# A change to a kernel

A Trainium2 kernel in raw Bass. Each change is traced through the code before it is run; then its result is given, and at the end why.

## The inputs

From the reference program:

~~~python
kernel_name = 'mk_gnn_resnorm_d1_gnn_r8_9e3543'
~~~

The reference program's inputs, by name, type and shape:

~~~text
x: float32 [384, 1024]
src: int32 [6144]
dst: int32 [6144]
edge_type_5: int32 [6144]
L0_gnn_edge_type_weights: float32 [4]
L0_gnn_wq: float32 [1024, 1024]
L0_gnn_bq: float32 [1024]
L0_gnn_wk: float32 [1024, 1024]
L0_gnn_bk: float32 [1024]
L0_gnn_wv: float32 [1024, 1024]
L0_gnn_bv: float32 [1024]
L0_gnn_wiq: float32 [1024, 1024]
L0_gnn_biq: float32 [1024]
L0_gnn_wik: float32 [1024, 1024]
L0_gnn_bik: float32 [1024]
L0_gnn_wiv: float32 [1024, 1024]
L0_gnn_biv: float32 [1024]
L0_gnn_wo: float32 [1024, 1024]
L0_gnn_bo: float32 [1024]
~~~

## The kernel

This version passes the check below. Parts that the changes do not touch are left out, as marked.

~~~python
from contextlib import ExitStack
import concourse.bass as bass
import numpy as np
from concourse import mybir
F32 = mybir.dt.float32
F32R = mybir.dt.float32r
BF16 = mybir.dt.bfloat16
FP16 = mybir.dt.float16
I32 = mybir.dt.int32
ACT = mybir.ActivationFunctionType
ALU = mybir.AluOpType
AX_X = mybir.AxisListType.X
ds = bass.ds
P = 128
N = 384
NT = N // P
F = 1024
KT = F // P
HEADS = 16
D = F // HEADS
PAIRS = HEADS // 2
HALF = 512
ETYPES = 4
LN_EPS = 1e-5
E = 6144
CHUNKS = E // P
GC = 8
GROUPS = CHUNKS // GC
GE = GC * P
PACK = 8
DH = N // PACK
RING = 4
L1_TILES = 3 * KT
IV_TILE = L1_TILES
PAIR_TILE = IV_TILE + KT
WO_TILE = PAIR_TILE + 2 * PAIRS
TILES = WO_TILE + KT
LAST_TILES = TILES - RING
SCORE_PLACES = (3, 4, 5)
TRANSPOSES_FROM, VALUES_FROM = 2, 5
LEAD = 2
POOL_COLS = 832
FIRST_TILES, FIRST_COLS = LEAD + RING, 448
WARM_UP = 16
HALVES = (slice(0, HALF), slice(HALF, F))
V2_PIECES = [[(2 * n + h, HALVES[h]) for h in range(2)] for n in range(NT)]
OUT_PIECES = [[(6, HALVES[0]), (7, HALVES[1])], [(0, HALVES[0]), (1, HALVES[1])],
              [(2, HALVES[0]), (3, slice(HALF, F - HALF // 2)), (4, slice(F - HALF // 2, F))]]
NEG = -3.0e38
SCALE = 1.0 / 8.0
BITS = slice(0, DH)
CODES = slice(DH, 2 * DH)
def pool_cols(t):
    if isinstance(t, int) and t == 1:
        return slice(HALF, HALF + HALF // 2)
    return slice(0, FIRST_COLS if isinstance(t, int) and t < FIRST_TILES else POOL_COLS)
def gnn_layer(nc, x_t, x_rows, weights, bias_cols, bias_rows, edge_weights, edge_cols, edge_rows,
              key_rows, src_rows, out):
    with ExitStack() as ctx:
        def sb(name, shape, dt):
            return ctx.enter_context(nc.sbuf_tensor(name, shape, dt))
        def sem(name):
            return ctx.enter_context(nc.semaphore(name))
        x_hi, x_lo = sb("x_hi", [P, KT, N], F32R), sb("x_lo", [P, KT, N], F32R)
        att_hi, att_lo = x_hi, x_lo
        h_hi, h_lo = sb("h_hi", [P, L1_TILES, N], F32R), sb("h_lo", [P, L1_TILES, N], F32R)
        V0 = 2 * KT
        q_high, k_parts = h_hi[:, V0:V0 + 4, :], h_lo[:, V0:V0 + 4, :]
        q_low = h_hi[:, V0 + 7, :], h_lo[:, V0 + 7, :]
        pt_hi, pt_lo = h_hi[:, V0 + 4:V0 + 7, :], h_lo[:, V0 + 4:V0 + 7, :]
        w_raw = sb("w_raw", [P, RING, F], F32)
# ... lines 72 to 74 left out
        EVEN_HIGH, EVEN_LOW, ODD_LOW, ODD_HIGH, ZERO, ODD_AGAIN = range(6)
# ... lines 76 to 88 left out
        def w_part(t, s, cols):
            if isinstance(t, int) and t >= LAST_TILES:
                place = slice((t - LAST_TILES) * F + cols.start, (t - LAST_TILES) * F + cols.stop)
                return h_hi_flat[:, place], h_lo_flat[:, place]
            return w_hi[:, s, cols], w_lo[:, s, cols]
        def x_raw(k):
            return v2_flat[:, N * k:N * (k + 1)]
        v2_16 = v2_flat.bitcast(BF16)
        node_hot = v2_16[:, 0:NT * GE].rearrange("p (t e) -> p t e", t=NT)
# ... lines 98 to 135 left out
        bank = [ctx.enter_context(nc.psum_tensor(f"bank{i}", [P, HALF], F32)) for i in range(8)]
        acc = bank[6:8]
        score_bank = [bank[i] for i in (0, 1, 2, 3, 0, 1)]
        def pt_bank(a, g):
            if isinstance(a, int) and a == PAIRS - 1:
                return bank[(2, 3)[g % 2]]
            return bank[(0, 2, 3)[g % 3]]
        out_bank = [bank[i] for i in (4, 5)]
        gather_ps = bank[5][:, 0:GC * DH].rearrange("p (c d) -> p c d", c=GC)
        scatter_ps, last_scatter_ps = (b[:, 0:NT * 2 * DH].rearrange("p (t d) -> p t d", t=NT)
                                       for b in (bank[4], acc[1]))
        def v_pair(a):
            return v2[:, :, ds(a * P, P)].rearrange("p n (h d) -> p n h d", h=2)
        def v_slots(par, first, last):
            step = last - first
            return vp[:, par, :, :].rearrange("p n (z d) -> p n z d", z=6)[:, :, first:last + 1:step, :]
        raw_loaded = [sem(f"raw_loaded{s}") for s in range(RING)]
        x_loaded = [sem(f"x_loaded{s}") for s in range(KT)]
# ... lines 154 to 159 left out
        x_hi_done, x_lo_done = sem("x_hi_done"), sem("x_lo_done")
        w_hi_done, w_lo_dve, w_lo_pool = sem("w_hi_done"), sem("w_lo_dve"), sem("w_lo_pool")
        q_doubled = sem("q_doubled")
        first_half_hi, first_half_lo = sem("first_half_hi"), sem("first_half_lo")
# ... lines 164 to 184 left out
            sem(n) for n in ("y_ready", "var_ready", "std_ready", "rstd_ready", "out_act", "out_dve"))
        stored = sem("stored")
        dve_step = sem("dve_step")
        act_step = sem("act_step")
        pool_step = sem("pool_step")
        block = ctx.enter_context(nc.Block())
        @block.sync
        def _(sp):
            def first_tile(s):
                sp.dma_start(w_raw[:, s, :], weights[s, :, :]).then_inc(raw_loaded[s], 16)
            def load_tile(t, s):
                sp.wait_ge(w_hi_done, t - RING + 1)
                sp.wait_ge(w_lo_dve, t - RING + 1)
                sp.wait_ge(w_lo_pool, t - RING + 1)
                sp.dma_start(w_raw[:, s, :], weights[ds(t, 1), :, :].rearrange("a p n -> (a p) n"))\
                  .then_inc(raw_loaded[s], 16)
            def load_rows(g, slot):
                sp.dma_start(keyb[:, slot, :], key_rows[ds(g, 1), :].to_broadcast([P, GE]))\
                  .then_inc(rows_loaded, 16)
                sp.dma_start(srcb[:, slot, :], src_rows[ds(g, 1), :].to_broadcast([P, GE]))\
                  .then_inc(rows_loaded, 16)
            first_tile(0)
            for k in range(KT):
                sp.dma_start(x_raw(k), x_t[:, k, :]).then_inc(x_loaded[k], 16)
            first_tile(1)
            sp.dma_start(bcol[:, :], bias_cols).then_inc(small_loaded, 16)
            sp.dma_start(ew[:, :], edge_weights.to_broadcast([P, ETYPES])).then_inc(small_loaded, 16)
            sp.wait_ge(edge_prep, 1)
            sp.dma_start(key_rows.rearrange("g (c e) -> (g c) e", e=P), er_key[:, :]).then_inc(scratch_stored, 16)
            sp.dma_start(src_rows.rearrange("g (c e) -> (g c) e", e=P), er_src[:, :]).then_inc(scratch_stored, 16)
            first_tile(2)
            sp.wait_ge(scratch_stored, 32)
            load_rows(0, 0)
            first_tile(3)
            with sp.Fori(1, GROUPS) as g:
                for s in range(RING):
                    load_tile(RING * g + s, s)
                    if s == 1:
                        sp.wait_ge(rows_loaded, 32 * g)
                        sp.wait_ge(mov_ready, g)
                        load_rows(g, ds(g % 2, 1))
            sp.dma_start(row[:, :], bias_rows[0:1, :].to_broadcast([P, F])).then_inc(biv_loaded, 16)
            with sp.Fori(GROUPS, TILES // RING) as g:
                for s in range(RING):
                    load_tile(RING * g + s, s)
            for n in range(NT):
                for h, half in enumerate(HALVES):
                    if n < NT - 1:
                        sp.wait_ge(out_act, 2 * n + h + 1)
                    else:
                        sp.wait_ge((out_dve, out_act)[h], (1, 2 * n + 1)[h])
                    sp.dma_start(out[n * P:(n + 1) * P, half], res[:, n, half]).then_inc(stored, 16)
            sp.wait_ge(stored, 16 * 2 * NT)
        @block.gpsimd
        def _(pool):
# ... lines 240 to 246 left out
            nc.gpsimd.affine_select(out=ident[:, :], in_=ident[:, :], compare_op=ALU.not_equal, fill=1.0, base=0,
                                    pattern=[[1, P]], channel_multiplier=-1).then_inc(consts, 1)
            def low_part(t, s):
                pool.wait_ge(w_hi_done, t + 1)
                cols = pool_cols(t)
                hi, lo = w_part(t, s, cols)
                nc.gpsimd.tensor_tensor(lo, w_raw[:, s, cols], hi.bitcast(F32), ALU.subtract)\
                    .then_inc(w_lo_pool, 1)
            def v_low(a, par):
                pool.wait_ge(vp_hi_done, a + 1)
                highs, lows = v_slots(par, EVEN_HIGH, ODD_HIGH), v_slots(par, EVEN_LOW, ODD_LOW)
                for n in range(NT):
                    nc.gpsimd.tensor_tensor(lows[:, n, :, :], v_pair(a)[:, n, :, :],
                                            highs[:, n, :, :].bitcast(F32), ALU.subtract)
                nc.gpsimd.tensor_copy(v_slots(par, ODD_AGAIN - 1, ODD_AGAIN)[:, :, 1, :],
                                      highs[:, :, 1, :].bitcast(F32)).then_inc(vp_done, 1)
            def att_low(a):
                pool.wait_ge(att_hi_done, a + 1)
                nc.gpsimd.tensor_tensor(att_lo[:, ds(a, 1), :].rearrange("p a n -> p (a n)"), att_sum,
                                        att_hi[:, ds(a, 1), :].rearrange("p a n -> p (a n)").bitcast(F32),
                                        ALU.subtract).then_inc(att_lo_done, 1)
            for t in range(FIRST_TILES):
                low_part(t, t % RING)
            with pool.Fori(1, PAIR_TILE // RING) as g:
                for s in range(RING):
                    low_part(RING * g + (s + LEAD), (s + LEAD) % RING)
            def step(j, par):
                t = PAIR_TILE + 2 * j
                s0 = (2 * par + LEAD) % RING
                if not (isinstance(j, int) and j == 0):
                    v_low(j - 1, 1 - par)
                low_part(t + LEAD, s0)
                if not (isinstance(j, int) and j < 2):
                    att_low(j - 2)
                low_part(t + LEAD + 1, s0 + 1)
            step(0, 0)
            step(1, 1)
            pool.wait_ge(res_loaded, 16)
            pool.wait_ge(bo_loaded, 16)
            with pool.Fori(1, PAIRS // 2) as jj:
# ... lines 287 to 289 left out
                step(2 * jj + 1, 1)
            assert PAIRS // 2 - 1 == NT
            low_part(WO_TILE + 2, 2)
            v_low(PAIRS - 1, 1)
            low_part(WO_TILE + 3, 3)
            for i in range(RING):
                if i == 1:
                    att_low(PAIRS - 2)
                if i == RING - 1:
                    att_low(PAIRS - 1)
                low_part(LAST_TILES + i, i)
        @block.scalar
        def _(act):
# ... lines 303 to 306 left out
            def high_part(t, s, raws):
                act.wait_ge(raw_loaded[s], 16 * raws)
                nc.scalar.activation(w_part(t, s, slice(0, F))[0], w_raw[:, s, :], ACT.Copy).then_inc(w_hi_done, 1)
            def split(t, s, raws):
                act.wait_ge(tile_done, t - RING + 1)
                high_part(t, s, raws)
# ... lines 313 to 320 left out
            def group(g, first=False):
                for s in range(RING):
                    t = RING * g + s
                    late = first and s < LEAD
                    if not late:
                        high_part(t + LEAD, (s + LEAD) % RING, g + 1 + (s + LEAD) // RING)
                    act.wait_ge(tile_done, t + 1)
                    nc.scalar.activation(h_hi[:, ds(t, 1), :].rearrange("p a n -> p (a n)"), acc[s % 2][:, 0:N],
                                         ACT.Identity, bias=bcol[:, ds(t, 1)]).then_inc(acc_hi, 1)
                    if late:
                        high_part(t + LEAD, s + LEAD, 1)
                    if s == 1:
                        if first:
                            act.wait_ge(x_lo_done, KT)
                            act.wait_ge(consts_dve, 2)
                        else:
                            act.wait_ge(scattered, g)
                    if s in (1, 2):
                        for c in range(GC // 2 * (s - 1), GC // 2 * s):
                            ins = nc.scalar.activation(edge_hot[:, c, :], iota_h[:, :], ACT.Square,
                                                       bias=src_neg[:, ds(GC * g + c, 1)])
                        ins.then_inc(act_step, 1)
                    if s == 3:
                        for c in range(2):
                            act.wait_ge(act_step, 2 * g + 2)
                            part = edge_hot[:, GC // 2 * c:GC // 2 * (c + 1), :]
                            ins = nc.scalar.activation(part, part, ACT.Relu, bias=1.0, scale=-1.0)
                        ins.then_inc(edge_hot_ready, 1)
# ... lines 349 to 355 left out
            nc.scalar.activation(ew_ln[:, :], ew_exp[:, :], ACT.Ln, bias=1.0).then_inc(softplus_ln, 1)
            for t in range(IV_TILE, PAIR_TILE):
                split(t + LEAD, (t + LEAD) % RING, (t + LEAD) // RING + 1)
            def evacuate(t, u, slot, which):
                act.wait_ge(tile_done, t + 1)
                for h in range(2):
                    here = slice(h * D, (h + 1) * D)
                    ins = nc.scalar.activation((q_high, k_parts)[which][here, 2 * slot + h, :],
                                               acc[which][here, 0:N], ACT.Identity, bias=bcol[here, ds(u, 1)])
                ins.then_inc(acc_hi, 1)
            def double(par, h):
                here, there = slice(h * D, (h + 1) * D), slice((1 - h) * D, (2 - h) * D)
                nc.scalar.activation(q_high[there, 2 * par + h, :], q_high[here, 2 * par + h, :].bitcast(F32),
                                     ACT.Copy).then_inc(q_doubled, 1)
            def att_half_out(a, h):
                pe_groups = 2 * NT * a + (NT + NT * h)
                act.wait_ge(pv_done, pe_groups)
                here, there = slice(h * D, (h + 1) * D), slice((1 - h) * D, (2 - h) * D)
                nc.scalar.activation(att_half[here, :], out_bank[h][there, 0:N], ACT.Copy).then_inc(half_done, 1)
            def att_high(a):
                act.wait_ge(sum_done, 2 * a + 2)
                nc.scalar.activation(att_hi[:, ds(a, 1), :].rearrange("p a n -> p (a n)"), att_sum,
                                     ACT.Copy).then_inc(att_hi_done, 1)
            def v_high(a, par):
                nc.scalar.activation(v_slots(par, EVEN_HIGH, ODD_HIGH), v_pair(a), ACT.Copy).then_inc(vp_hi_done, 1)
            def exps(a, tiles=range(2 * NT)):
                for i in tiles:
                    act.wait_ge(masked, 2 * NT * a + (i + 1))
                    nc.scalar.activation(probs[:, i, :], probs[:, i, :], ACT.Exp, bias=neg_max[:, i:i + 1],
                                         scale=-1.0, accum_out=row_sum[:, i:i + 1]).then_inc(exp_done, 1)
            def pt_high(a, groups):
                for g in groups:
                    act.wait_ge(pt_ready, 2 * NT * a + (g + 1))
                    if g >= NT:
                        act.wait_ge(pv_done, 2 * NT * a + (g - NT + 1))
                    nc.scalar.activation(pt_hi[:, g % 3, :], pt_bank(a, g)[:, 0:N], ACT.Copy)\
                        .then_inc(pt_hi_done, 1)
            def step(j, par, first=0):
                t = PAIR_TILE + 2 * j
                a = j - 1
                s0 = (2 * par + LEAD) % RING
                raws = (t + LEAD) // RING + 1 if isinstance(j, int) else first
                attend = not (isinstance(j, int) and j < 1)
                split(t + LEAD, s0, raws)
                if attend:
                    if isinstance(j, int) and a == 0:
                        act.wait_ge(v2_ready, 2 * NT)
                        act.dma_start(res[:, :, :], x_rows).then_inc(res_loaded, 16)
                        act.dma_start(row[:, :], bias_rows[1:2, :].to_broadcast([P, F])).then_inc(bo_loaded, 16)
                    v_high(a, 1 - par)
                    if isinstance(j, int) and j < 2:
                        exps(a)
                    else:
                        att_half_out(a - 1, 1)
                        exps(a)
                if attend:
                    pt_high(a, (0, 1))
                evacuate(t, L1_TILES + 2 * j, par, 0)
                act.wait_ge(acc_hi, L1_TILES + 1 + 2 * j)
                for h in range(2):
                    if attend:
                        pt_high(a, (2 + h,))
                    double(par, h)
                if not (isinstance(j, int) and j < 2):
                    att_high(a - 1)
                if attend:
                    pt_high(a, (4, 5))
                evacuate(t + 1, L1_TILES + 1 + 2 * j, par, 1)
                if attend:
                    att_half_out(a, 0)
                split(t + LEAD + 1, s0 + 1, raws)
            step(0, 0)
            step(1, 1)
            with act.Fori(1, PAIRS // 2) as jj:
                step(2 * jj, 0, first=jj + (PAIR_TILE + LEAD) // RING + 1)
                step(2 * jj + 1, 1, first=jj + (PAIR_TILE + 2 + LEAD) // RING + 1)
            a = PAIRS - 1
            split(WO_TILE + 2, 2, (WO_TILE + 2) // RING + 1)
            v_high(a, 1)
            att_half_out(a - 1, 1)
            exps(a, range(0, 3))
            split(WO_TILE + 3, 3, (WO_TILE + 3) // RING + 1)
            exps(a, range(3, 6))
            act.wait_ge(tile_done, WO_TILE)
            for i in range(RING):
                if i == 1:
# ... lines 442 to 446 left out
                if i == 3:
                    att_half_out(a, 1)
                    att_high(a)
                high_part(LAST_TILES + i, i, LAST_TILES // RING + 1)
                if i == 1:
                    pt_high(a, (2, 3))
            for n in range(NT):
# ... lines 454 to 456 left out
                act.wait_ge(rstd_ready, n + 1)
                for half in HALVES if n < NT - 1 else HALVES[1:]:
                    nc.scalar.activation(res[:, n, half], res[:, n, half], ACT.Identity, bias=shift[:, n:n + 1],
                                         scale=rstd[:, n:n + 1]).then_inc(out_act, 1)
        @block.vector
        def _(dve):
            steps = [0, 0]
            def then_settle(ins):
                steps[1] += 1
                ins.then_inc(dve_step, 1)
                dve.wait_ge(dve_step, steps[0] + steps[1])
            def new_part(before):
                steps[0], steps[1] = before, 0
# ... lines 470 to 475 left out
            nc.vector.scalar_tensor_tensor(out=er_key[:, :], in0=er[:, 0, :], scalar=float(N), in1=er[:, 1, :],
                                           op0=ALU.mult, op1=ALU.add).then_inc(edge_prep, 1)
            def low_part(t, s):
                dve.wait_ge(w_hi_done, t + 1)
                cols = slice(pool_cols(t).stop, F)
                hi, lo = w_part(t, s, cols)
                nc.vector.tensor_tensor(lo, w_raw[:, s, cols], hi.bitcast(F32), ALU.subtract)\
                    .then_inc(w_lo_dve, 1)
            low_part(0, 0)
            for k in range(KT):
                dve.wait_ge(x_hi_done, k + 1)
                nc.vector.tensor_tensor(x_lo[:, k, :], x_raw(k), x_hi[:, k, :].bitcast(F32),
                                        ALU.subtract).then_inc(x_lo_done, 1)
            half = HALVES[0]
            dve.wait_ge(first_half_hi, 1)
            nc.vector.tensor_tensor(w_lo[:, 1, half], w_raw[:, 1, half], w_hi[:, 1, half].bitcast(F32),
                                    ALU.subtract).then_inc(first_half_lo, 1)
            low_part(1, 1)
            src_i, dst_i, typ_i = ec[:, 0, :], ec[:, 1, :], ec[:, 2, :]
            nc.vector.tensor_scalar(src_neg[:, :], src_i, -1.0, None, ALU.mult)
            nc.vector.scalar_tensor_tensor(out=key[:, :], in0=src_i, scalar=float(N), in1=dst_i,
                                           op0=ALU.mult, op1=ALU.add)
            nc.vector.tensor_scalar(dhi[:, :], dst_i, 3, None, ALU.logical_shift_right)
            nc.vector.tensor_scalar(four[:, :], typ_i, 0.0, float(ETYPES), ALU.is_equal, ALU.mult)
            then_settle(nc.vector.tensor_scalar(dlo[:, :], dst_i, PACK - 1, None, ALU.bitwise_and))
            nc.vector.tensor_tensor(bit[:, :], one_i[:, :], dlo[:, :], ALU.logical_shift_left)
            nc.vector.tensor_tensor(code_i[:, :], four[:, :], typ_i, ALU.add)
            then_settle(nc.vector.tensor_scalar(dlo3[:, :], dlo[:, :], 3.0, None, ALU.mult))
            then_settle(nc.vector.tensor_tensor(packed_i[:, :], code_i[:, :], dlo3[:, :], ALU.logical_shift_left))
            nc.vector.tensor_copy(bitf[:, :], bit[:, :])
            nc.vector.tensor_copy(codef[:, :], packed_i[:, :])
# ... lines 507 to 509 left out
            def one_hots_by_node(g, slot, first=False):
                dve.wait_ge(rows_loaded, 32 * g + 32)
                if not first:
                    dve.wait_ge(gathered, g)
                    for t in range(NT):
                        ins = nc.vector.tensor_scalar(node_hot[:, t, :],
                                                      srcb[:, slot, :].rearrange("p a e -> p (a e)"),
                                                      node_f[:, t:t + 1], None, ALU.is_equal)
                    ins.then_inc(node_hot_ready, 1)
                    dve.wait_ge(mov_ready, g + 1)
                nc.vector.tensor_tensor(sel[:, :, :], iota_i[:, None, 0:DH].to_broadcast([P, GC, DH]),
                                        dhi[:, ds(GC * g, GC)].unsqueeze(2).to_broadcast([P, GC, DH]),
                                        ALU.is_equal)
            def count_later(g, slot, chunks):
                for c in chunks:
                    n = GE - P * c
                    dve.wait_ge(dve_step, steps[0] + steps[1] - 2)
                    steps[1] += 1
                    nc.vector.scalar_tensor_tensor(
                        out=unread[:, c % 3, 0:n], in0=keyb[:, slot, P * c:GE].rearrange("p a e -> p (a e)"),
                        scalar=key[:, ds(GC * g + c, 1)], in1=later[:, 0:n],
                        op0=ALU.is_equal, op1=ALU.mult, accum_out=n_later[:, c:c + 1]).then_inc(dve_step, 1)
            def choose(g, first=False):
                mine = ds(GC * g, GC)
                lost = n_later
                if first:
                    dve.wait_ge(dve_step, steps[0] + steps[1])
                else:
                    dve.wait_ge(gathered, g + 1)
                    then_settle(nc.vector.tensor_tensor(picked[:, :, :], gather_ps, sel[:, :, :], ALU.mult))
                    with nc.allow_low_precision(reason="one term of each sum counts, an integer below 256"):
                        then_settle(nc.vector.reduce_sum(occ_i[:, :], picked[:, :, :], axis=AX_X))
                    then_settle(nc.vector.tensor_tensor(hit[:, :], occ_i[:, :], bit[:, mine], ALU.bitwise_and))
                    lost = lose
                    then_settle(nc.vector.tensor_tensor(lost[:, :], hit[:, :], n_later[:, :], ALU.add))
                nc.vector.scalar_tensor_tensor(out=win_bit[:, :], in0=lost[:, :], scalar=0.0, in1=bitf[:, mine],
                                               op0=ALU.is_equal, op1=ALU.mult)
                then_settle(nc.vector.scalar_tensor_tensor(out=win_code[:, :], in0=lost[:, :], scalar=0.0,
                                                           in1=codef[:, mine], op0=ALU.is_equal, op1=ALU.mult))
                nc.vector.tensor_tensor(mov[:, :, BITS], sel[:, :, :],
                                        win_bit[:, :].unsqueeze(2).to_broadcast([P, GC, DH]), ALU.mult)
                nc.vector.tensor_tensor(mov[:, :, CODES], sel[:, :, :],
                                        win_code[:, :].unsqueeze(2).to_broadcast([P, GC, DH]), ALU.mult)\
                    .then_inc(mov_ready, 1)
            def add_to_table(g, sums, cols=slice(0, 2 * DH)):
                dve.wait_ge(scattered, g)
                then_settle(nc.vector.tensor_tensor(table[:, :, cols], sums[:, :, cols], table[:, :, cols],
                                                    ALU.add))
                nc.vector.tensor_copy(table_bits[:, :, :], table[:, :, BITS]).then_inc(table_ready, 1)
            def evacuate(t, s):
                dve.wait_ge(acc_hi, t + 1)
                nc.vector.scalar_tensor_tensor(
                    out=h_lo[:, ds(t, 1), :].rearrange("p a n -> p (a n)"), in0=acc[s % 2][:, 0:N],
                    scalar=bcol[:, ds(t, 1)],
                    in1=h_hi[:, ds(t, 1), :].rearrange("p a n -> p (a n)").bitcast(F32),
                    op0=ALU.add, op1=ALU.subtract).then_inc(acc_free, 1)
            dve.wait_ge(small_loaded, 32)
            def group(g, slot, first=False):
                t = RING * g
                if first:
                    evacuate(t, 0)
                    low_part(t + LEAD, 2)
                    one_hots_by_node(g, slot, first)
                    count_later(g, slot, range(0, 1))
                else:
                    one_hots_by_node(g, slot)
                    low_part(t + LEAD, 2)
                    count_later(g, slot, range(0, 1))
                    evacuate(t, 0)
                    add_to_table(g, scatter_ps)
                if first:
                    evacuate(t + 1, 1)
                low_part(t + LEAD + 1, 3)
                count_later(g, slot, range(1, 3))
                if not first:
                    evacuate(t + 1, 1)
                count_later(g, slot, range(3, 5))
                low_part(t + LEAD + 2, 0)
                if first:
                    evacuate(t + 2, 2)
                count_later(g, slot, range(5, GC))
                if not first:
                    evacuate(t + 2, 2)
                choose(g, first)
                low_part(t + LEAD + 3, 1)
                evacuate(t + 3, 3)
            group(0, ds(0, 1), first=True)
            before = steps[1]
            STEPS_PER_GROUP = 6 + GC
            with dve.Fori(1, GROUPS) as g:
                new_part(STEPS_PER_GROUP * g + (before - STEPS_PER_GROUP))
                group(g, ds(g % 2, 1))
                assert steps[1] == STEPS_PER_GROUP
            new_part(STEPS_PER_GROUP * (GROUPS - 1) + before)
            def lows(t):
                low_part(t + LEAD, (t + LEAD) % RING)
            lows(IV_TILE)
            lows(IV_TILE + 1)
            add_to_table(GROUPS, last_scatter_ps, CODES)
            then_settle(nc.vector.tensor_copy(tab_i[:, :, :], table[:, :, CODES]))
            for r in range(PACK):
                ins = nc.vector.tensor_scalar(field[:, :, :, r], tab_i[:, :, :], 3 * r, PACK - 1,
                                              ALU.logical_shift_right, ALU.bitwise_and)
            then_settle(ins)
            then_settle(nc.vector.tensor_copy(codes, field[:, :, :, :].rearrange("p t d r -> p t (d r)")))
            then_settle(nc.vector.tensor_scalar(ident4[:, :], ident[:, :], float(ETYPES), None, ALU.mult))
            for t in range(NT):
                ins = nc.vector.scalar_tensor_tensor(out=diag[:, t, :], in0=codes[:, t, t * P:(t + 1) * P],
                                                     scalar=0.0, in1=ident4[:, :], op0=ALU.is_equal,
                                                     op1=ALU.mult)
            then_settle(ins)
            for t in range(NT):
                block_t = codes[:, t, t * P:(t + 1) * P]
                ins = nc.vector.tensor_tensor(block_t, block_t, diag[:, t, :], ALU.add)
            then_settle(ins)
            lows(IV_TILE + 2)
            then_settle(nc.vector.tensor_scalar(ew_pos[:, :], ew[:, :], 0.0, None, ALU.max))
            dve.wait_ge(softplus_ln, 1)
            then_settle(nc.vector.tensor_tensor(soft[:, :], ew_ln[:, :], ew_pos[:, :], ALU.add))
            then_settle(nc.vector.tensor_scalar(soft[:, :], soft[:, :], 1.0 / SCALE, None, ALU.mult))
            then_settle(nc.vector.tensor_scalar(mask[:, :, :], codes, 0.0, NEG, ALU.is_equal, ALU.mult))
            for c in range(ETYPES):
                then_settle(nc.vector.tensor_scalar(pick1, codes, float(c + 1), soft[:, c:c + 1],
                                                    ALU.is_equal, ALU.mult))
                then_settle(nc.vector.tensor_tensor(mask[:, :, :], mask[:, :, :], pick1, ALU.add))
                lows(IV_TILE + 3 + c)
            lows(IV_TILE + 7)
            dve.wait_ge(biv_loaded, 16)
            for n in range(NT):
                for h in range(2):
                    if 2 * n + h < 5:
                        dve.wait_ge(v2_acc, 2 * n + h + 1)
                    else:
                        dve.wait_ge(tile_done, PAIR_TILE)
                    nc.vector.tensor_tensor(v2[:, n, h * HALF:(h + 1) * HALF], bank[2 * n + h][:, :],
                                            row[:, h * HALF:(h + 1) * HALF], ALU.add).then_inc(v2_ready, 1)
            def evacuate_pair(u, slot, which):
                dve.wait_ge(acc_hi, u + 1)
                for h in range(2):
                    here, there = slice(h * D, (h + 1) * D), slice((1 - h) * D, (2 - h) * D)
                    low = k_parts[there, 2 * slot + h, :] if which else q_low[slot][here, :]
                    ins = nc.vector.scalar_tensor_tensor(
                        out=low, in0=acc[which][here, 0:N], scalar=bcol[here, ds(u, 1)],
                        in1=(q_high, k_parts)[which][here, 2 * slot + h, :].bitcast(F32),
                        op0=ALU.add, op1=ALU.subtract)
                ins.then_inc(acc_free, 1)
            def add_halves(a, h):
                dve.wait_ge(half_done, 2 * a + (h + 1))
                if h == 0 and not (isinstance(a, int) and a == 0):
                    dve.wait_ge(att_lo_done, a)
                here = slice(h * D, (h + 1) * D)
                nc.vector.tensor_tensor(att_sum[here, :], out_bank[h][here, 0:N], att_half[here, :], ALU.add)\
                    .then_inc(sum_done, 1)
            def mask_scores(a, i):
                dve.wait_ge(scores_ready, 2 * NT * a + (i + 1))
                dve.sem_inc(scores_seen, 1)
                nc.vector.tensor_tensor_reduce(out=probs[:, i, :], in0=score_bank[i][:, 0:N], in1=mask[:, i // 2, :],
                                               scale=-SCALE, scalar=3.0e38, op0=ALU.add, op1=ALU.min,
                                               accum_out=neg_max[:, i:i + 1]).then_inc(masked, 1)
            def normalise(a, tiles):
                dve.wait_ge(exp_done, 2 * NT * a + (tiles[-1] + 1))
                cols = slice(tiles[0], tiles[-1] + 1, 2)
                then_settle(nc.vector.reciprocal(row_inv[:, cols], row_sum[:, cols]))
                for i in tiles:
                    nc.vector.tensor_scalar(probs[:, i, :], probs[:, i, :], row_inv[:, i:i + 1], None,
                                            ALU.mult).then_inc(probs_ready, 1)
            def pt_low(a, groups):
                for g in groups:
                    dve.wait_ge(pt_hi_done, 2 * NT * a + (g + 1))
                    nc.vector.tensor_tensor(pt_lo[:, g % 3, :], pt_bank(a, g)[:, 0:N],
                                            pt_hi[:, g % 3, :].bitcast(F32), ALU.subtract)\
                        .then_inc(pt_lo_done, 1)
            def attention(a, u=None, par=None):
                if not (isinstance(a, int) and a == 0):
                    dve.wait_ge(pt_ready, 2 * NT * a)
                for i in range(5):
                    mask_scores(a, i)
                normalise(a, (0, 2))
                normalise(a, (4,))
                mask_scores(a, 5)
                if u is None:
                    low_part(WO_TILE + 3, 3)
                normalise(a, (1, 3))
                pt_low(a, (0,))
                normalise(a, (5,))
                pt_low(a, (1,))
                if not (isinstance(a, int) and a == 0):
                    add_halves(a - 1, 1)
                if u is None:
                    low_part(LAST_TILES, 0)
                pt_low(a, (2,))
                if u is not None:
                    evacuate_pair(u, par, 0)
                pt_low(a, (3,))
            def step(j, par):
                t = PAIR_TILE + 2 * j
                a = j - 1
                s0 = (2 * par + LEAD) % RING
                attend = not (isinstance(j, int) and j < 1)
                low_part(t + LEAD, s0)
                if attend:
                    attention(a, L1_TILES + 2 * j, par)
                    pt_low(a, (4, 5))
                else:
                    evacuate_pair(L1_TILES + 2 * j, par, 0)
                evacuate_pair(L1_TILES + 1 + 2 * j, par, 1)
                if attend:
                    add_halves(a, 0)
                low_part(t + LEAD + 1, s0 + 1)
            SOFTMAX_STEPS = 4
            step(0, 0)
            step(1, 1)
            before = steps[0] + steps[1]
            with dve.Fori(1, PAIRS // 2) as jj:
                new_part(2 * SOFTMAX_STEPS * jj + (before - 2 * SOFTMAX_STEPS))
                step(2 * jj, 0)
                step(2 * jj + 1, 1)
                assert steps[1] == 2 * SOFTMAX_STEPS
            new_part(before + 2 * SOFTMAX_STEPS * (PAIRS // 2 - 1))
            a = PAIRS - 1
            low_part(WO_TILE + 2, 2)
            attention(a)
            for i in range(1, RING):
                if i == 2:
                    pt_low(a, (4,))
                    add_halves(a, 0)
                    pt_low(a, (5,))
                if i == 3:
                    add_halves(a, 1)
                low_part(LAST_TILES + i, i)
            dve.wait_ge(res_ready, NT)
            for n in range(NT):
                for i, (b, cols) in enumerate(OUT_PIECES[n]):
                    part = res[:, n, cols]
                    dve.wait_ge(y_ready, 2 * n + i + 1)
                    then_settle(nc.vector.tensor_tensor(part, bank[b][:, 0:cols.stop - cols.start], part, ALU.add))
                    ins = nc.vector.bn_stats(stats[:, n, 6 * i:6 * i + 6], part)
                then_settle(ins)
                nc.vector.bn_aggr(mean_var[:, n, :], stats[:, n, 0:6 * i + 6]).then_inc(var_ready, 1)
                dve.wait_ge(std_ready, n + 1)
                then_settle(nc.vector.reciprocal(rstd[:, n:n + 1], std[:, n:n + 1]))
                nc.vector.scalar_tensor_tensor(out=shift[:, n:n + 1], in0=mean_var[:, n, 0:1], scalar=-1.0,
                                               in1=rstd[:, n:n + 1], op0=ALU.mult, op1=ALU.mult)\
                    .then_inc(rstd_ready, 1)
            left = res[:, n, HALVES[0]]
            nc.vector.tensor_scalar(left, left, mean_var[:, n, 0:1], rstd[:, n:n + 1],
                                    ALU.subtract, ALU.mult).then_inc(out_dve, 1)
        @block.tensor
        def _(pe):
            def tile_ready(t):
                pe.wait_ge(w_lo_dve, t + 1)
                pe.wait_ge(w_lo_pool, t + 1)
            def by_outputs(out_ps, s, k, moving_hi, moving_lo):
                cols = slice(k * P, (k + 1) * P)
                pe.matmul(out_ps, w_hi[:, s, cols], moving_hi, start=(k == 0), stop=False)
                pe.matmul(out_ps, w_hi[:, s, cols], moving_lo, start=False, stop=False)
                return pe.matmul(out_ps, w_lo[:, s, cols], moving_hi, start=False, stop=(k == KT - 1))
            def by_nodes(pieces, t, left_hi, left_lo, start, stop):
                last = []
                for i, (left, which) in enumerate(((left_hi, 0), (left_hi, 1), (left_lo, 0))):
                    for b, cols in pieces:
                        ins = pe.matmul(bank[b][:, 0:cols.stop - cols.start], left,
                                        w_part(t, t % RING, cols)[which],
                                        start=(start and i == 0), stop=(stop and i == 2))
                        if i == 2:
                            last.append(ins)
                return last
            def gather(g):
                pe.wait_ge(table_ready, g)
                pe.wait_ge(node_hot_ready, g)
                for c in range(GC):
                    for t in range(NT):
                        ins = pe.matmul(gather_ps[:, c, :], node_hot[:, t, c * P:(c + 1) * P], table_bits[:, t, :],
                                        start=(t == 0), stop=(t == NT - 1))
                ins.then_inc(gathered, 1)
            def scatter(g, sums, cols=slice(0, 2 * DH)):
                pe.wait_ge(edge_hot_ready, g)
                pe.wait_ge(mov_ready, g + 1)
                for t in range(NT):
                    for c in range(GC):
                        ins = pe.matmul(sums[:, t, cols], edge_hot[:, c, t * P:(t + 1) * P], mov[:, c, cols],
                                        start=(c == 0), stop=(c == GC - 1))
                ins.then_inc(scattered, 1)
# ... lines 793 to 795 left out
            def group(g, first=False):
                for s in range(RING):
                    t = RING * g + s
                    by_halves = first and s == 1
                    if by_halves:
                        pe.wait_ge(first_half_lo, 1)
                    else:
                        tile_ready(t)
                    pe.wait_ge(acc_free, t + 1)
                    for k in range(KT):
                        if first and s == 0:
                            pe.wait_ge(x_lo_done, k + 1)
                        if by_halves and k == KT // 2:
                            tile_ready(t)
                        ins = by_outputs(acc[s % 2][:, 0:N], s, k, x_hi[:, k, :], x_lo[:, k, :])
                    ins.then_inc(tile_done, 1)
                    if s == 0 and not first:
                        scatter(g, scatter_ps)
                    if s == 1 and not first:
                        gather(g)
            group(0, first=True)
            with pe.Fori(1, GROUPS) as g:
                group(g)
            for k in range(KT):
                t = IV_TILE + k
                tile_ready(t)
                if k == 0:
# ... lines 823 to 825 left out
                for n in range(NT):
                    if k == 0 and n == 2:
                        pe.wait_ge(mov_ready, GROUPS + 1)
                    cols = slice(n * P, (n + 1) * P)
                    last = by_nodes(V2_PIECES[n], t, h_hi[:, V0 + k, cols], h_lo[:, V0 + k, cols],
                                    k == 0, k == KT - 1)
# ... lines 832 to 840 left out
            def scores(a, par, b):
                q = slice(b * P, (b + 1) * P)
                if b == 0:
                    pe.wait_ge(q_doubled, 2 * a + 2)
# ... lines 845 to 849 left out
                for h in range(2):
                    here = slice(h * D, (h + 1) * D)
                    pe.matmul(score_bank[2 * b + h][:, 0:N], q_low[par][here, q], k_parts[here, 2 * par + h, :],
                              start=False, stop=True).then_inc(scores_ready, 1)
            def transposes(a, g):
                h, m = divmod(g, NT)
                pe.wait_ge(probs_ready, 2 * NT * a + NT * (h + 1))
                for b in range(NT):
                    ins = pe.transpose(pt_bank(a, g)[:, b * P:(b + 1) * P],
                                       probs[:, 2 * b + h, m * P:(m + 1) * P], ident[:, :])
                ins.then_inc(pt_ready, 1)
            def values(a, par, g):
                h, m = divmod(g, NT)
                if g == 0:
                    pe.wait_ge(vp_done, a + 1)
                if m == 0 and not (isinstance(a, int) and a == 0):
                    pe.wait_ge(sum_done, 2 * a + (h - 1))
                pe.wait_ge(pt_lo_done, 2 * NT * a + (g + 1))
                def product(slots, pt, start=False, stop=False):
                    rows = D * len(slots)
                    return pe.matmul(out_bank[h][0:rows, 0:N], vp[:, par, m, slots.start * D:slots.stop * D],
                                     pt[:, g % 3, :], start=start, stop=stop)
                both = range(ODD_LOW, ODD_HIGH + 1) if h else range(EVEN_HIGH, EVEN_LOW + 1)
# ... lines 873 to 880 left out
            def step(j, par):
                start = isinstance(j, int) and j < 1
                more = not (isinstance(j, int) and j < 2)
                a = j - 1
                t = PAIR_TILE + 2 * j
                for which in range(2):
                    tile_ready(t + which)
                    pe.wait_ge(acc_free, L1_TILES + 2 * j + (which + 1))
                    for k in range(KT):
                        ins = by_outputs(acc[which][:, 0:N], 2 * par + which, k, h_hi[:, which * KT + k, :],
                                         h_lo[:, which * KT + k, :])
                        if k == KT - 1:
                            ins.then_inc(tile_done, 1)
                        if start:
                            continue
                        if which == 0:
                            if more and KT - VALUES_FROM + k < 2 * NT:
                                values(a - 1, par, KT - VALUES_FROM + k)
                            if k == SCORE_PLACES[0]:
                                pe.wait_ge(acc_free, L1_TILES + 2 + 2 * j)
                                if isinstance(a, int) and a == 0:
                                    pe.wait_ge(v2_ready, 2 * NT)
                            if k in SCORE_PLACES:
                                scores(a, 1 - par, SCORE_PLACES.index(k))
                        else:
                            if k >= VALUES_FROM:
                                values(a, 1 - par, k - VALUES_FROM)
                            if 0 <= k - TRANSPOSES_FROM < 2 * NT:
                                transposes(a, k - TRANSPOSES_FROM)
            step(0, 0)
            step(1, 1)
            with pe.Fori(1, PAIRS // 2) as jj:
                step(2 * jj, 0)
                step(2 * jj + 1, 1)
            def project(n, k, pieces=slice(None)):
                if n == 0:
                    tile_ready(WO_TILE + k)
                    pe.wait_ge(att_lo_done, k + 1)
                cols = slice(n * P, (n + 1) * P)
                return by_nodes(OUT_PIECES[n][pieces], WO_TILE + k, att_hi[:, k, cols], att_lo[:, k, cols],
                                k == 0, k == KT - 1)
# ... lines 922 to 968 left out
_OUT = (N, F)
def kernel(x, src, dst, edge_type_5, L0_gnn_edge_type_weights, L0_gnn_wq, L0_gnn_bq, L0_gnn_wk, L0_gnn_bk,
# ... lines 971 to 974 left out
    def by_out(w):
        return np.asarray(w).reshape(KT, P, KT, P).transpose(0, 3, 2, 1).reshape(KT, P, F)
    def by_in(w):
        return np.asarray(w).T.reshape(KT, P, F)
# ... lines 979 to 998 left out
    args = [nc.dram_tensor(n, v.shape, mybir.dt.from_np(v.dtype), kind="ExternalInput").ap()
            for n, v in arrays.items()]
    key_rows = nc.dram_tensor("key_rows", (GROUPS, GE), F32, kind="Internal").ap()
    src_rows = nc.dram_tensor("src_rows", (GROUPS, GE), FP16, kind="Internal").ap()
    out = nc.dram_tensor("out", _OUT, F32, kind="ExternalOutput").ap()
# ... lines 1004 to 1007 left out
~~~

## The check

Each version is built for the chip and then run in the instruction-level simulator with its race detector on. The run must end, and the outputs must be finite and agree with the reference within bounds. A version can fail by a data race, a semaphore race, a deadlock, NaN or inf, wrong values, a read of memory that it has not written, or a refusal by the build. The simulator fills memory that was never written with NaN and refuses most reads of bytes that still belong to an earlier tile.

## Change 1, to the kernel above

~~~diff
--- before.py
+++ after.py
@@ -39,8 +39,7 @@
 SCORE_PLACES = (3, 4, 5)
 TRANSPOSES_FROM, VALUES_FROM = 2, 5
 LEAD = 2
-POOL_COLS = 832
-FIRST_TILES, FIRST_COLS = LEAD + RING, 448
+SHARED_TILES, FIRST_COLS = 2, 448
 WARM_UP = 16
 HALVES = (slice(0, HALF), slice(HALF, F))
 V2_PIECES = [[(2 * n + h, HALVES[h]) for h in range(2)] for n in range(NT)]
@@ -53,7 +52,7 @@
 def pool_cols(t):
     if isinstance(t, int) and t == 1:
         return slice(HALF, HALF + HALF // 2)
-    return slice(0, FIRST_COLS if isinstance(t, int) and t < FIRST_TILES else POOL_COLS)
+    return slice(0, FIRST_COLS if isinstance(t, int) and t < SHARED_TILES else F)
 def gnn_layer(nc, x_t, x_rows, weights, bias_cols, bias_rows, edge_weights, edge_cols, edge_rows,
               key_rows, src_rows, out):
     with ExitStack() as ctx:
@@ -194,7 +193,6 @@
                 sp.dma_start(w_raw[:, s, :], weights[s, :, :]).then_inc(raw_loaded[s], 16)
             def load_tile(t, s):
                 sp.wait_ge(w_hi_done, t - RING + 1)
-                sp.wait_ge(w_lo_dve, t - RING + 1)
                 sp.wait_ge(w_lo_pool, t - RING + 1)
                 sp.dma_start(w_raw[:, s, :], weights[ds(t, 1), :, :].rearrange("a p n -> (a p) n"))\
                   .then_inc(raw_loaded[s], 16)
@@ -265,7 +263,7 @@
                 nc.gpsimd.tensor_tensor(att_lo[:, ds(a, 1), :].rearrange("p a n -> p (a n)"), att_sum,
                                         att_hi[:, ds(a, 1), :].rearrange("p a n -> p (a n)").bitcast(F32),
                                         ALU.subtract).then_inc(att_lo_done, 1)
-            for t in range(FIRST_TILES):
+            for t in range(LEAD + RING):
                 low_part(t, t % RING)
             with pool.Fori(1, PAIR_TILE // RING) as g:
                 for s in range(RING):
@@ -491,6 +489,7 @@
             nc.vector.tensor_tensor(w_lo[:, 1, half], w_raw[:, 1, half], w_hi[:, 1, half].bitcast(F32),
                                     ALU.subtract).then_inc(first_half_lo, 1)
             low_part(1, 1)
+            assert SHARED_TILES == 2
             src_i, dst_i, typ_i = ec[:, 0, :], ec[:, 1, :], ec[:, 2, :]
             nc.vector.tensor_scalar(src_neg[:, :], src_i, -1.0, None, ALU.mult)
             nc.vector.scalar_tensor_tensor(out=key[:, :], in0=src_i, scalar=float(N), in1=dst_i,
@@ -568,30 +567,25 @@
                 t = RING * g
                 if first:
                     evacuate(t, 0)
-                    low_part(t + LEAD, 2)
                     one_hots_by_node(g, slot, first)
                     count_later(g, slot, range(0, 1))
                 else:
                     one_hots_by_node(g, slot)
-                    low_part(t + LEAD, 2)
                     count_later(g, slot, range(0, 1))
                     evacuate(t, 0)
                     add_to_table(g, scatter_ps)
                 if first:
                     evacuate(t + 1, 1)
-                low_part(t + LEAD + 1, 3)
                 count_later(g, slot, range(1, 3))
                 if not first:
                     evacuate(t + 1, 1)
                 count_later(g, slot, range(3, 5))
-                low_part(t + LEAD + 2, 0)
                 if first:
                     evacuate(t + 2, 2)
                 count_later(g, slot, range(5, GC))
                 if not first:
                     evacuate(t + 2, 2)
                 choose(g, first)
-                low_part(t + LEAD + 3, 1)
                 evacuate(t + 3, 3)
             group(0, ds(0, 1), first=True)
             before = steps[1]
@@ -601,10 +595,6 @@
                 group(g, ds(g % 2, 1))
                 assert steps[1] == STEPS_PER_GROUP
             new_part(STEPS_PER_GROUP * (GROUPS - 1) + before)
-            def lows(t):
-                low_part(t + LEAD, (t + LEAD) % RING)
-            lows(IV_TILE)
-            lows(IV_TILE + 1)
             add_to_table(GROUPS, last_scatter_ps, CODES)
             then_settle(nc.vector.tensor_copy(tab_i[:, :, :], table[:, :, CODES]))
             for r in range(PACK):
@@ -622,7 +612,6 @@
                 block_t = codes[:, t, t * P:(t + 1) * P]
                 ins = nc.vector.tensor_tensor(block_t, block_t, diag[:, t, :], ALU.add)
             then_settle(ins)
-            lows(IV_TILE + 2)
             then_settle(nc.vector.tensor_scalar(ew_pos[:, :], ew[:, :], 0.0, None, ALU.max))
             dve.wait_ge(softplus_ln, 1)
             then_settle(nc.vector.tensor_tensor(soft[:, :], ew_ln[:, :], ew_pos[:, :], ALU.add))
@@ -632,8 +621,6 @@
                 then_settle(nc.vector.tensor_scalar(pick1, codes, float(c + 1), soft[:, c:c + 1],
                                                     ALU.is_equal, ALU.mult))
                 then_settle(nc.vector.tensor_tensor(mask[:, :, :], mask[:, :, :], pick1, ALU.add))
-                lows(IV_TILE + 3 + c)
-            lows(IV_TILE + 7)
             dve.wait_ge(biv_loaded, 16)
             for n in range(NT):
                 for h in range(2):
@@ -687,26 +674,19 @@
                 normalise(a, (0, 2))
                 normalise(a, (4,))
                 mask_scores(a, 5)
-                if u is None:
-                    low_part(WO_TILE + 3, 3)
                 normalise(a, (1, 3))
                 pt_low(a, (0,))
                 normalise(a, (5,))
                 pt_low(a, (1,))
                 if not (isinstance(a, int) and a == 0):
                     add_halves(a - 1, 1)
-                if u is None:
-                    low_part(LAST_TILES, 0)
                 pt_low(a, (2,))
                 if u is not None:
                     evacuate_pair(u, par, 0)
                 pt_low(a, (3,))
             def step(j, par):
-                t = PAIR_TILE + 2 * j
                 a = j - 1
-                s0 = (2 * par + LEAD) % RING
                 attend = not (isinstance(j, int) and j < 1)
-                low_part(t + LEAD, s0)
                 if attend:
                     attention(a, L1_TILES + 2 * j, par)
                     pt_low(a, (4, 5))
@@ -715,7 +695,6 @@
                 evacuate_pair(L1_TILES + 1 + 2 * j, par, 1)
                 if attend:
                     add_halves(a, 0)
-                low_part(t + LEAD + 1, s0 + 1)
             SOFTMAX_STEPS = 4
             step(0, 0)
             step(1, 1)
@@ -727,16 +706,11 @@
                 assert steps[1] == 2 * SOFTMAX_STEPS
             new_part(before + 2 * SOFTMAX_STEPS * (PAIRS // 2 - 1))
             a = PAIRS - 1
-            low_part(WO_TILE + 2, 2)
             attention(a)
-            for i in range(1, RING):
-                if i == 2:
-                    pt_low(a, (4,))
-                    add_halves(a, 0)
-                    pt_low(a, (5,))
-                if i == 3:
-                    add_halves(a, 1)
-                low_part(LAST_TILES + i, i)
+            pt_low(a, (4,))
+            add_halves(a, 0)
+            pt_low(a, (5,))
+            add_halves(a, 1)
             dve.wait_ge(res_ready, NT)
             for n in range(NT):
                 for i, (b, cols) in enumerate(OUT_PIECES[n]):
@@ -757,8 +731,9 @@
         @block.tensor
         def _(pe):
             def tile_ready(t):
-                pe.wait_ge(w_lo_dve, t + 1)
                 pe.wait_ge(w_lo_pool, t + 1)
+                if isinstance(t, int) and t < SHARED_TILES:
+                    pe.wait_ge(w_lo_dve, t + 1)
             def by_outputs(out_ps, s, k, moving_hi, moving_lo):
                 cols = slice(k * P, (k + 1) * P)
                 pe.matmul(out_ps, w_hi[:, s, cols], moving_hi, start=(k == 0), stop=False)
~~~

### Trace

1. The diff, hunk by hunk.
 - Constants: `POOL_COLS` and `FIRST_TILES` go; `SHARED_TILES = 2` arrives.
 - `pool_cols`: tile 0 gives 0:448, tile 1 gives 512:768, every other tile 0:1024.
 - `load_tile` (SP): `wait_ge(w_lo_dve, t - RING + 1)` is removed before the DMA into `w_raw[:, s, :]`.
 - Pool: the first loop is `range(LEAD + RING)`, still 6 trips.
 - DVE: an assert is added. Every `low_part` for t >= 2 is removed from the groups, `lows`, `attention`, `step` and the tail. These touched `w_raw`, `w_lo`, or `h_lo` for the last tiles, and `w_lo_dve`.
 - `tile_ready` (PE): it waits on `w_lo_pool` always, and on `w_lo_dve` only for Python-int t < 2.

2. Is `w_lo` fully written for every tile? Tile 0: Pool 0:448, DVE 448:1024. Tile 1: DVE 0:512 under `first_half_lo`, Pool 512:768, DVE 768:1024. Tiles 2 to 5 come from Pool's first loop. The Pool `Fori` has g = 1..7, since PAIR_TILE = 32 and RING = 4: tiles 6..33. Steps j = 0..7 give 34..49, and WO_TILE = 48, so WO+2 = 50, WO+3 = 51, then LAST_TILES 52..55. TILES = 56. Each tile is written once by Pool over all 1024 columns, so coverage is complete.

3. Do the counts match? `w_lo_pool` reaches t+1 after tile t, as before. `w_lo_dve` ends at 2; the PE asks for 1 at t=0 and 2 at t=1 in `group(0, first=True)`, where t is a Python int. Inside the `Fori` t is not an int, or it is at least 4, so no wait on `w_lo_dve` remains there. Nothing waits for 3, and no printed wait hangs on this counter.

4. Does the new Pool share overwrite `w_lo` while the PE reads it? Tile 4, slot 0: Pool waits `w_hi_done` >= 5. ACT makes `high_part(4)` at s=2 of group 0, after `act.wait_ge(tile_done, 2)` at s=1, and the PE had finished tile 0 by then. `split` waits `tile_done` >= t-3 in a later trip, for example t=34 with `tile_done` >= 31. The ordering through ACT covers the whole slot whichever engine writes it. DVE's own `w_lo` writes for tiles 0 and 1 are covered too, since the PE still waits for `w_lo_dve` there.

5. Last tiles: `w_part` places 52..55 in `h_hi_flat`/`h_lo_flat` 0:4096, which is rows 0 to 10 of 384 columns. ACT waits `tile_done` >= 48 before high parts, so the Q/K products that read those rows are done. `q_high`, `k_parts` and `pt_*` start at row 16 or above and stay clear.

6. Which reads of `w_raw` must finish before SP reloads a slot? ACT's high part, Pool's low part, and for tiles 0 and 1 also DVE's. First trip of SP's `Fori`, g=1, s=0: `load_tile(4, 0)` now waits `w_hi_done` >= 1 and `w_lo_pool` >= 1, then writes all of `w_raw[:, 0, :]`. DVE's `low_part(0, 0)` reads `w_raw[:, 0, 448:1024]` and signals only `w_lo_dve`, which SP no longer reads.

7. Does something else order that read before the DMA? SP's earlier waits are `edge_prep` >= 1 and `scratch_stored` >= 32. On DVE, the instruction that increments `edge_prep` stands before `low_part(0, 0)`, so it says nothing about the later read. `scratch_stored` comes from SP's own DMAs of `er_key` and `er_src`. `w_hi_done` 1 is ACT's high part of tile 0; that increment is what DVE itself waits for before it reads. `w_lo_pool` 1 is Pool's 448 columns of tile 0; the printed `low_part` on Pool waits only for `w_hi_done`. `tile_done` is absent from `load_tile`. No chain leads from the end of DVE's read to SP.

8. Could an omitted line order it? Lines 240 to 246 (Pool set-up) and 303 to 306 and 313 to 320 (ACT) are left out. A wait there on an increment made by DVE after `low_part(0, 0)` would close it. The Pool set-up builds constants, and tile 0's high part is what starts DVE's low part, so a wait for DVE's result before that high part would be circular. Only an unseen Pool wait remains, and the verdict does not rest on one.

9. The same question for g=1, s=1: `load_tile(5, 1)` waits `w_hi_done` >= 2 and `w_lo_pool` >= 2. DVE reads `w_raw[:, 1, 0:512]` and `w_raw[:, 1, 768:1024]` after all eight `x_lo` subtractions. Pool's tile 1 part waits for `w_hi_done` >= 2, not for those. The intermediate `first_half_lo` is waited for only by the PE. Tile 1 is open as well. At s=2, tile 6 replaces tile 2, which DVE no longer reads, so the removed wait is harmless from there on, and likewise in a middle trip such as tile 20 over tile 16.

10. Does the order in time matter? Pool is slower per element than DVE for two inputs (the Trainium skill's GPSIMD page says about 2x), so Pool's 448 columns may well end after DVE's 576, and values may be right. That is timing only: engines run independently and synchronise through semaphores, as the skill's architecture page states. DVE may be late behind its earlier edge work.

11. Did removed PE waits on `w_lo_dve` also guard banks? `acc` is guarded by `acc_free`; `out_bank` by `sum_done`. Transpose banks: g=3 waits `probs_ready`, whose last increment follows `pt_low(a, (0,))`; g=4 follows `values(a, ., 1)`, which waits `pt_lo_done` for g=1. The next step's scores follow `values` of g=3..5, issued at k=0..2. For V at k=7 the PE reads `h_lo` row 23, written by `evacuate(23)`; its wait on DVE may be in left-out lines 823 to 825, so this stays undecided.

12. Weighing: coverage, counts and `w_lo` reuse close. The reload of `w_raw` slots 0 and 1 by tiles 4 and 5 against DVE's reads of tiles 0 and 1 has lost its only printed ordering. The forecast is a data race between SP's DMA write and DVE's read of `w_raw[:, 0, 448:1024]`, met first in the first trip of the reload loop. Correct values by luck of timing would not remove it, and no hang is expected.

Verdict before the run: it fails with a data race (chance of passing: 17 in 100).

### Result

The version failed with a data race.

~~~text
RaceCondition: Single-core race (core 0)
WRITE(w_raw) without proper synchronization with prior op READ(w_raw) which is DVE instruction #7, but this WRITE is only synchronized with DVE instructions through #6. The current op is SDMA packets on HWDGE queue of SP (qSPDynamicHW) engines 0,1,2,3,4,5,6,7,8,9,10,11,12,13,14,15 (#18 on engine 0).
Prior Instruction I-1029 : DVE TensorTensor wait:S[w_hi_done]>=1 out=[dt.float32r@w_lo_set+448:[[4096, 128], [1, 576]]] in=[dt.float32@w_raw_set+448:[[4096, 128], [1, 576]], dt.float32@w_hi_set+448:[[4096, 128], [1, 576]]] op=AluOpType.subtract  update:S[w_lo_dve]++1
Current Instruction I-87 :  SP DMACopy out=[dt.float32@w_raw_set:[[4096, 128], [1, 1024]], R64[SP_bcreg0_lo:SP_bcreg0_hi]] in=[dt.float32@weights_set:R[SP_tmp_85][[1024, 128], [1, 1024]], R64[SP_bcreg0_lo:SP_bcreg0_hi]] queue=qSPDynamicHW mode=Copy oob_is_err=True cce_op=AluOpType.bypass single_packet=False ant_dge_precooked=True  update:S[raw_loaded0]+=16
~~~

## Trying a fix

Steps 6 and 7 found it: SP's DMA I-87 refills `w_raw` slot 0, unordered after DVE's I-1029, the 576 columns from 448. Step 9 adds slot 1. SP needs `w_lo_dve` >= 2 once before its first reload loop; later tiles have no DVE read.

~~~diff
--- before.py
+++ after.py
@@ -215,4 +215,5 @@
             load_rows(0, 0)
             first_tile(3)
+            sp.wait_ge(w_lo_dve, SHARED_TILES)
             with sp.Fori(1, GROUPS) as g:
                 for s in range(RING):
~~~

DVE's second increment of `w_lo_dve` follows both its reads of slot 1 and its read of slot 0, so one wait covers both reloads. Only two increments remain, and both need only tiles 0 and 1 and the x loads, all issued earlier, so no cycle is expected. The remaining risk is an ordering formerly carried by `w_lo_dve` elsewhere: row 23 of `h_lo`, or banks in the left-out tail. Likely other waits hold there. Chance of passing: 79 in 100.

The patched version passed the check.

The run confirms that the one added wait cures both reloads; the patched version was not run on a chip. It holds `load_tile(4, 0)` until the tile 1 reads finish, though that reload needs only `w_lo_dve` >= 1. "both need only tiles 0 and 1 and the x loads" is false: in DVE's queue `er_key` is computed first, from `er`. "Likely other waits hold there" guessed at left-out lines.

## Why change 1 failed

The deciding rule comes from the Trainium skill's architecture overview: engines run in parallel and only semaphores order them. A wait on the event that lets a read begin says nothing of its end. Before the change, `sp.wait_ge(w_lo_dve, t - RING + 1)` in `load_tile` protected each reload. A chip is exposed too: if DVE lags, it subtracts from tile 4's bytes and `w_lo` is wrong. How often that happens was not run.

The trace in hindsight. The verdict was right, and steps 6 and 7 decided it.

Step 2 is false in "Each tile is written once by Pool over all 1024 columns": Pool writes 448 columns of tile 0 and 256 of tile 1, and 1024 only from tile 2 on, as the same step's opening says.

Step 8 left open an unseen Pool wait in the omitted lines; the result settles that none orders this read. Step 11 left the `h_lo` row 23 question open on left-out lines; the patched version passes, so the checker finds no fault there. Step 9's tile 1 pair is not named by the message; the same added wait orders it.

To carry over. When work moves from one engine to another and its semaphore waits are removed, list the tiles that the old engine still reads, and check that each reload of their buffer is still ordered after that engine's last read, by a direct wait or through a chain of waits, and not only after the events that allowed the read to start.
